# A change to a kernel

A Trainium2 kernel in raw Bass for eight cores. Each change is traced through the code before it is run; then its result is given, and at the end why.

## The inputs

The reference program's inputs, by name, type and shape, before any split over the cores:

~~~text
L0_attn_x: float32 [8, 512, 128]
L0_attn_Wq: float32 [128, 128]
L0_attn_bq: float32 [128]
L0_attn_Wk: float32 [128, 128]
L0_attn_bk: float32 [128]
L0_attn_Wv: float32 [128, 128]
L0_attn_bv: float32 [128]
L0_attn_Wo: float32 [128, 128]
L0_attn_bo: float32 [128]
L0_ffn_g1: float32 [128]
L0_ffn_be1: float32 [128]
L0_ffn_mix_w: float32 [128, 128]
L0_ffn_mix_b: float32 [128]
L0_ffn_g2: float32 [128]
L0_ffn_be2: float32 [128]
L0_ffn_router_w: float32 [128, 8]
L0_ffn_w1: float32 [8, 128, 512]
L0_ffn_b1: float32 [8, 512]
L0_ffn_w2: float32 [8, 512, 128]
L0_ffn_b2: float32 [8, 128]
L0_c: float32 [8, 128]
L0_wmod: float32 [128, 768]
L1_attn_phase: float32 [4, 128]
L1_attn_Wq: float32 [128, 512]
L1_attn_bq: float32 [512]
L1_attn_Wk: float32 [128, 512]
L1_attn_bk: float32 [512]
L1_attn_Wv: float32 [128, 512]
L1_attn_bv: float32 [512]
L1_attn_Wo: float32 [512, 128]
L1_attn_bo: float32 [128]
L1_ffn_Wqkv: float32 [6, 128, 3072]
L1_ffn_q_scale: float32 [6, 64]
L1_ffn_k_scale: float32 [6, 64]
L1_ffn_Wo: float32 [6, 1024, 128]
L1_ffn_ln_g: float32 [6, 128]
L1_ffn_ln_b: float32 [6, 128]
L1_ffn_W1: float32 [6, 128, 682]
L1_ffn_b1: float32 [6, 682]
L1_ffn_W2: float32 [6, 341, 128]
L1_ffn_b2: float32 [6, 128]
L1_c: float32 [8, 128]
L1_wmod: float32 [128, 768]
~~~

## The kernel

This version passes the check below. Parts that the changes do not touch are left out, as marked.

~~~python
from contextlib import ExitStack
import numpy as np
import concourse.bass as bass
from concourse import mybir
F32 = mybir.dt.float32
BF16 = mybir.dt.bfloat16
ACT = mybir.ActivationFunctionType
ALU = mybir.AluOpType
AX_X = mybir.AxisListType.X
CORES = 8
B, T, D = 1, 512, 128
P = 128
TT = T // P
# ... lines 14 to 16 left out
BANK = 512
NEG = -1e30
H0, HD0 = 16, 8
# ... lines 20 to 26 left out
def constants():
# ... lines 28 to 31 left out
    center = (np.eye(P) - 1.0 / P).astype(f)
    c["square"] = np.concatenate([center, mean, c["ident"]], 1)
    half = HD0 // 2
    inv = (1.0 / f(10000.0) ** (np.arange(0, HD0, 2, dtype=f) / f(HD0))).astype(f)
    ang = (np.arange(T, dtype=f)[:, None] * inv[None, :]).astype(f)
    d = np.arange(P) % HD0
# ... lines 38 to 44 stand in the diff
            pick[32 * part + h, h, :] = 1
    c["pick"] = pick.reshape(P, E0 * P)
    c["lower"] = np.broadcast_to(np.tril(np.ones((E0, E0), f), -1).reshape(1, -1), (P, E0 * E0)).copy()
    t = np.arange(P) % TB
    c["mask1"] = np.where(t[:, None] == t[None, :], 0, NEG).astype(f)
    q = (np.arange(P) % WIN)[:, None]
    k = np.arange(2 * WIN)[None, :]
    ok = (q <= k) & (q >= k - WIN)
    first = ok & ((np.arange(P)[:, None] >= 64) | (k >= WIN))
    c["mask2"] = np.concatenate([np.where(ok, 0, NEG), np.where(first, 0, NEG)], 1).astype(f)
    hf = np.arange(0, HD2, 2, dtype=f)
    inv = (1.0 / f(10000.0) ** (hf / f(HD2))).astype(f)
    tok = np.arange(T, dtype=f)
    ang = (tok[:, None] * inv[None, :]).astype(f)
    ang = np.concatenate([ang, ang], 1)
    base = ((hf + f(0.4 * HD2)) / f(1.4 * HD2)).astype(f)
    power = ((tok - T // 2) / f(WIN // 2)).astype(f)
    scale = (base[None, :] ** power[:, None]).astype(f)
    scale = np.concatenate([scale, scale], 1)
    sign = np.where(np.arange(HD2) < HD2 // 2, -1, 1).astype(f)
    cos, sin = np.cos(ang).astype(f), (np.sin(ang) * sign).astype(f)
    co = np.stack([cos * scale, cos / scale], 1).reshape(TT, P, 2, HD2).transpose(1, 0, 2, 3)
    si = np.stack([sin * scale, sin / scale], 1).reshape(TT, P, 2, HD2).transpose(1, 0, 2, 3)
# ... lines 68 to 85 left out
class Core:
# ... lines 87 to 91 left out
    def sb(self, ctx, name, shape, dt=F32):
        return ctx.enter_context(self.nc.sbuf_tensor(self.fresh(name), shape, dt))
    def ps(self, ctx, name, shape, dt=F32):
        return ctx.enter_context(self.nc.psum_tensor(self.fresh(name), shape, dt))
    def sem(self, name):
        return self.ctx.enter_context(self.nc.semaphore(name))
class Norm:
    def __init__(self, core, ctx, source, target, scale, shift, bank=None, work=None):
        self.S, self.source, self.target, self.scale, self.shift = core, source, target, scale, shift
        self.before = core.normed
# ... lines 102 to 118 left out
    def rstd(self, act, i):
# ... lines 120 to 123 left out
        act.activation(self.work[:, i, :], self.work[:, i, :], ACT.Exp, scale=-0.5).then_inc(self.S.norm_sems["rstd"], 1)
# ... lines 125 to 129 left out
        to = self.target(i)
# ... lines 131 to 133 left out
    def applied(self, eng, i):
        eng.wait_ge(self.S.norm_sems["applied"], self.count(i))
def half_of(x):
    return lambda i: x[:, 0, HT * i:HT * i + HT]
def modulation(core, pe, out, l, j):
    return pe.matmul(out, core.wmod[:, l, P * j:P * j + P], core.silu[:, l:l + 1], start=True, stop=True)
def finish_modulation(core, dve):
    S, raw = core, core.mod_raw
# ... lines 142 to 158 left out
def attention0(core, A, C, loads, load_mask):
    nc, S = core.nc, core
    names = ("projected rope_step split_step cast_step v_done v_ready spilled_q spilled_k score_done max_ready part_step "
             "mod_done mod_taken maxt_done rows_taken rows_ready gated st_done exp_done pv_done o_ready ot_done onorm_step of_done of_ready "
             "y_done zeroed ones_set ones_ready rows_cleared").split()
    sm = {n: core.sem("a0_" + n) for n in names}
    squares_loaded, cond_loaded, qk_loaded, vo_loaded, ident_loaded, silu_ready, first_mod_done = (
        core.sem(n) for n in ("squares_loaded", "cond_loaded", "qk_loaded", "vo_loaded", "ident_loaded", "silu_ready",
                              "first_mod_done"))
    x_loaded = [core.sem(f"x{i}_loaded") for i in range(HALVES)]
    rope_loaded = [core.sem(f"rope0_{n}_loaded") for n in ("cos", "sin")]
    first_wmod_loaded, wmod_loaded = core.sem("first_wmod_loaded"), [core.sem(f"wmod{l}_loaded") for l in range(2)]
    NS = H0 * TT
    QB = 4
    GH = 4
    NG = H0 // GH
    GS = GH * TT
    NP = 3
# ... lines 177 to 190 stand in the diff
        pt = core.sb(ctx, "a0_pt", [P, NPT, T])
        scratch = [nc.dram_tensor("a0_scratch_q", (NP, HD0, H0, T), BF16, kind="Internal").ap().rearrange("i d h t -> d i h t"),
                   nc.dram_tensor("a0_scratch_k", (HD0, NP, H0, T), BF16, kind="Internal").ap()]
        parts = core.sb(ctx, "a0_parts", [P, 2, NP, T], BF16)
        ones = core.sb(ctx, "a0_ones", [NP, T], BF16)
        qs = core.sb(ctx, "a0_stacked", [P, 2, H0, T], BF16)
        vv = core.sb(ctx, "a0_v", [P, TT, H0, 32])
        mx = core.sb(ctx, "a0_max", [P, NG, TT, GH])
        low = core.sb(ctx, "a0_low", [P, 2, TT, GH], BF16)
        rem = core.sb(ctx, "a0_rem", [P, TT, GH])
        mparts = core.sb(ctx, "a0_maxparts", [P, TT, NP, GH])
# ... lines 202 to 208 stand in the diff
        og = core.ps(ctx, "a0_og", [P, 2, BANK])
        t1 = core.ps(ctx, "a0_turned", [P, BANK])
        norm = Norm(core, ctx, half_of(S.xr), half_of(S.h), S.mod[:, 0, 1, 0:1], S.mod[:, 0, 0, 0:1],
                    ring[:, MAXB:MAXB + HALVES, :].rearrange("p i (s t) -> p i s t", s=2),
                    rest[:, 1, :].rearrange("p (i t) -> p i t", i=HALVES))
# ... lines 214 to 220 stand in the diff
            eng.wait_ge(*PART_READY[i][x])
            eng.dma_start(scratch[x][:, i].rearrange("d h t -> h d t"), parts[:, x, i, :]).then_inc(sm["spilled_k" if x else "spilled_q"], 16)
        def lay(eng, x, part):
            heads = HEADS[part]
            cols = slice(T * heads.start, T * heads.stop)
            to = qs[0:KR, x, heads, :].rearrange("p h t -> p (h t)")
            if x == 0:
                rows = scratch[x].rearrange("d i h t -> (i d) (h t)")[:, cols]
# ... lines 229 to 241 stand in the diff
            def _(pool):
                pool.memset(qs[P // 2:P, :, :, :].rearrange("p x h t -> p (x h t)").bitcast(F32), 0.0).then_inc(sm["rows_cleared"], 1)
                pool.wait_ge(sm["rows_cleared"], 1)
                pool.memset(vv[:, :, :, :].rearrange("p c h m -> p (c h m)"), 0.0).then_inc(sm["zeroed"], 1)
                pool.wait_ge(sm["zeroed"], 1)
# ... lines 247 to 252 stand in the diff
                for i in range(HALVES):
                    sp.dma_start(half_of(S.xr)(i), A["L0_attn_x"][0, :, HT * i:HT * i + HT]).then_inc(x_loaded[i], 16)
# ... lines 255 to 261 stand in the diff
                sp.dma_start(S.wmod[:, 0, FIRST:], A["L0_wmod"][:, FIRST:]).then_inc(wmod_loaded[0], 16)
                sp.dma_start(S.wmod[:, 1, :], A["L1_wmod"]).then_inc(wmod_loaded[1], 16)
                sp.wait_ge(sm["ones_set"], 1)
                sp.wait_ge(sm["rows_cleared"], 1)
                sp.dma_start(qs[KR:KM, 1, :, :], ones[:, :].unsqueeze(1).broadcast_to([NP, H0, T])).then_inc(sm["ones_ready"], 16)
                for i in range(NP):
                    for x in range(2):
                        spill(sp, x, i)
                sp.wait_ge(sm["spilled_q"], 16 * NP)
                for part in range(len(HEADS)):
                    lay(sp, 0, part)
                for g in range(NG):
                    sp.wait_ge(sm["rows_taken"], g + 1)
                    for i in range(NP):
                        sp.dma_start(qs[KR + i:KR + i + 1, 0, :, :].rearrange("p (j g) t -> p g j t", g=NG)[:, g, :, :],
                                     mb[GH * i:GH * (i + 1), g % 2, :]).then_inc(sm["rows_ready"], 16)
                loads(sp)
            @block.tensor
            def _(pe):
                def project(i, half):
                    w = S.wqk[:, P * i:P * i + P]
                    return pe.matmul(ring[:, i, HT * half:HT * half + HT], w, half_of(S.h)(half), start=True, stop=True)
                def values():
                    pe.wait_ge(vo_loaded, 2 * 16)
                    for c in range(TT):
                        mm = pe.matmul(t1[:, P * c:P * c + P], S.h[:, 0, P * c:P * c + P], S.wvo[:, 0:P], start=True, stop=True)
                    mm.then_inc(sm["v_done"], 1)
                def turn_maxima(g):
                    pe.wait_ge(sm["part_step"], 6 * (g + 1))
                    if g:
# ... lines 292 to 299 stand in the diff
                    tr.then_inc(sm["maxt_done"], 1)
                def turn_out(g):
# ... lines 302 to 308 stand in the diff
                def turn_normed():
                    pe.wait_ge(sm["onorm_step"], 2 * NG)
                    pe.wait_ge(sm["rows_taken"], NG)
                    for c in range(TT):
                        tr = pe.transpose(t1[:, P * c:P * c + P], on[:, c, :], S.ident[:, :])
                    tr.then_inc(sm["of_done"], 1)
                def project_out():
                    pe.wait_ge(sm["of_ready"], 1)
                    pe.matmul(t1[:, :], S.wvo[:, P:2 * P], of[:, :], start=True, stop=True).then_inc(sm["y_done"], 1)
                def largest(n):
                    g, c, j = max_of(n)
                    h = head(g, j)
# ... lines 321 to 338 stand in the diff
                                       start=True, stop=True)
                    mm.then_inc(sm["score_done"], 1)
                def scores(n):
                    g, c, j = head_of(n)
# ... lines 343 to 352 stand in the diff
                    elif n >= NS - LAG:
                        pe.wait_ge(sm["max_ready"], NS)
                    pe.matmul(ring[:, score_bank[n], :], qs[:, 1, head(g, j), P * c:P * c + P], qs[:, 0, head(g, j), :],
                              start=True, stop=True).then_inc(sm["st_done"], 1)
                def weighted(q):
                    g, c, _ = head_of(QB * q)
                    if q == 0:
                        pe.wait_ge(sm["v_ready"], 1)
                    if c == 0 and g == 1:
                        pe.wait_ge(sm["mod_taken"], 1)
                    if c == 0 and g >= 2:
                        pe.wait_ge(sm["o_ready"], g - 1)
                    for n in range(QB * q, QB * q + QB):
                        j = n % GH
                        pe.wait_ge(sm["exp_done"], n + 1)
                        pe.matmul(og[32 * j:32 * j + 32, g % 2, :], vv[:, c, head(g, j), :], pt[:, n % NPT, :],
# ... lines 369 to 377 left out
                for j in range(2):
                    mm = modulation(core, pe, first_mod[:, j:j + 1], 0, j)
                mm.then_inc(first_mod_done, 1)
                pe.wait_ge(qk_loaded, 16)
                for half in range(HALVES):
                    norm.applied(pe, half)
                    for i in range(2):
                        mm = project(i, half)
                        if half:
                            mm.then_inc(sm["projected"], 1)
                for i in range(2, 4):
                    for half in range(HALVES):
# ... lines 390 to 405 stand in the diff
                        if n % QB == QB - 1 and n > QB:
                            weighted(n // QB - 1)
                        if n % GS == 7 and n > GS:
                            turn_out(n // GS - 1)
                    if step >= GS and step % GS == 2 and step // GS <= NG:
                        turn_maxima(step // GS - 1)
                weighted(NS // QB - 1)
                turn_out(NG - 1)
# ... lines 414 to 416 left out
            def _(act):
                def exp(n):
# ... lines 419 to 421 left out
                    act.activation(pt[:, n % NPT, :], ring[:, score_bank[n], :], ACT.Exp, scale=float(HD0) ** -0.5).then_inc(sm["exp_done"], 1)
                def take_maxima(g):
                    act.wait_ge(sm["maxt_done"], g + 1)
                    if g >= 2:
                        act.wait_ge(sm["rows_ready"], (g - 1) * 16 * NP)
                    act.activation(mb[:, g % 2, :], t1[0:NP * GH, :], ACT.Identity).then_inc(sm["rows_taken"], 1)
                def copy_out(g):
                    act.wait_ge(sm["pv_done"], GS * (g + 1))
                    if g >= 2:
                        act.wait_ge(sm["ot_done"], g - 1)
                    act.activation(os_[:, g % 2, :], og[:, g % 2, :], ACT.Identity).then_inc(sm["o_ready"], 1)
                act.dma_start(S.square[:, 0:2, :].rearrange("p n m -> p (n m)"), C["square"][:, 0:2 * P]).then_inc(squares_loaded, 16)
# ... lines 434 to 439 left out
                for i in range(HALVES):
                    norm.square(act, i)
                act.wait_ge(S.constants_set, 2)
                for i in range(HALVES):
# ... lines 444 to 456 stand in the diff
                    lay(act, 1, part)
                for step in range(GS, NS + LAG):
                    if step % GS == 2 and step // GS <= NG:
                        take_maxima(step // GS - 1)
                    n = step - LAG
                    if n >= 0:
                        exp(n)
                        if n % GS == 4 and n > GS:
                            copy_out(n // GS - 1)
                copy_out(NG - 1)
                act.wait_ge(sm["of_done"], 1)
                act.activation(of[:, :], t1[:, :], ACT.Identity).then_inc(sm["of_ready"], 1)
            @block.vector
            def _(dve):
                def rope(i):
                    table, to = ((S.cos0, ta), (S.sin0, tb))[i % 2]
                    at = 2 * (i % 2) + i // 2
                    dve.wait_ge(sm["projected"], i + 1)
                    dve.wait_ge(rope_loaded[i % 2], 16 * (1 + i % 2))
                    dve.scalar_tensor_tensor(out=to[:, i // 2, :], in0=ring[:, i, :],
                                             scalar=S.wqk[:, 4 * P + at:4 * P + at + 1], in1=table[:, :],
                                             op0=ALU.add, op1=ALU.mult).then_inc(sm["rope_step"], 1)
                def add_parts(x):
                    dve.wait_ge(sm["rope_step"], 2 * x + 2)
                    dve.tensor_tensor(qk[:, x, :], ta[:, x, :], tb[:, x, :], ALU.add).then_inc(sm["split_step"], 1)
                def first_rest(x):
                    dve.wait_ge(sm["split_step"], SUM[x])
                    dve.wait_ge(sm["cast_step"], FIRST_PART[x])
                    dve.tensor_tensor(rest[:, x, :], qk[:, x, :], parts[:, x, 0, :], ALU.subtract).then_inc(sm["split_step"], 1)
                def last_part(x):
                    dve.wait_ge(sm["split_step"], REST[x])
                    dve.wait_ge(sm["cast_step"], SECOND_PART[x])
# ... lines 489 to 496 left out
                def maximum(n):
                    g, c, j = max_of(n)
                    dve.wait_ge(sm["score_done"], n + 1)
                    dve.tensor_reduce(mx[:, g, c, j:j + 1], ring[:, max_bank[n], :], AX_X, ALU.max,
                                      negate=True).then_inc(sm["max_ready"], 1)
                def split_maxima(g):
# ... lines 503 to 509 left out
                    dve.wait_ge(sm["max_ready"], GS * (g + 1))
# ... lines 511 to 518 left out
                def normalize(g):
# ... lines 520 to 522 left out
                    dve.reciprocal(rc[:, :, :], t[:, :, :, HD0]).then_inc(sm["onorm_step"], 1)
                    dve.wait_ge(sm["onorm_step"], 2 * g + 1)
                    dve.tensor_tensor(o, t[:, :, :, 0:HD0], rc[:, :, :].unsqueeze(3).broadcast_to([P, TT, GH, HD0]),
                                      ALU.mult).then_inc(sm["onorm_step"], 1)
# ... lines 527 to 539 left out
                rope(2)
                rope(3)
                add_parts(1)
                for x in range(2):
                    first_rest(x)
# ... lines 545 to 550 stand in the diff
                    if step % GS == GS - 1 and step < NS:
                        split_maxima(step // GS)
# ... lines 553 to 561 stand in the diff
                        dve.wait_ge(vo_loaded, 2 * 16)
                        dve.tensor_tensor(gated_bias[:, :], S.wvo[:, 2 * P:2 * P + 1], S.mod[:, 0, 2, :], ALU.mult).then_inc(sm["gated"], 1)
                        dve.wait_ge(sm["gated"], 1)
                        dve.tensor_scalar(S.xr[:, 0, :], S.xr[:, 0, :], gated_bias[:, 0:1], None, ALU.add).then_inc(sm["gated"], 1)
                normalize(NG - 1)
# ... lines 567 to 570 left out
def norms_and_mix(core, gb, gains, mix_w, mix_b, mix_loaded):
    nc, S = core.nc, core
    mixed, step, added = core.sem("mix_done"), core.sem("mix_step"), core.sem("mix_added")
    with ExitStack() as ctx:
# ... lines 575 to 579 left out
        with nc.Block() as block:
# ... lines 581 to 604 left out
            def _(dve):
                for k, norm in enumerate(norms):
# ... lines 607 to 613 left out
                    if k == 1:
                        for i in range(HALVES):
# ... lines 616 to 618 left out
                            dve.scalar_tensor_tensor(out=tmp[:, i, :], in0=pm[:, i, :], scalar=mix_b[:, 0:1], in1=n,
                                                     op0=ALU.add, op1=ALU.add).then_inc(step, 1)
                            dve.wait_ge(step, i + 1)
                            dve.tensor_tensor(h, h, tmp[:, i, :], ALU.add).then_inc(added, 1)
def experts_stage(core, attention, later_loads, cast, rw, b1, b2, low, loaded, w1, w2):
    nc, S = core.nc, core
    FC = F0 // P
    sm = {n: core.sem("ex_" + n) for n in ("logits biases_taken step route_exp turned taken zeroed h_done h_ready y_done c_done "
                                           "c_ready y_ready acc_ready summed").split()}
    ROUTE = 19
    with ExitStack() as ctx:
# ... lines 630 to 633 left out
        part = core.sb(ctx, "rt_part", [P, 2, TT, E0], BF16)
# ... lines 635 to 642 left out
        py = core.ps(ctx, "ex_py", [P, 2, BANK])
# ... lines 644 to 646 left out
        LOGITS = NB1 + NB2
        with nc.Block() as block:
# ... lines 649 to 652 left out
            def _(pe):
# ... lines 654 to 660 left out
                def turn():
                    pe.wait_ge(sm["step"], ROUTE)
# ... lines 663 to 672 left out
                def down(e):
                    if e >= 2:
                        pe.wait_ge(sm["y_ready"], e - 1)
                    for f in range(FC):
                        n = e * FC + f
                        pe.wait_ge(sm["h_ready"], n + 1)
                        mm = pe.matmul(py[:, e % 2, :], w2[:, e, f, :], hs[:, n % (2 * FC), :], start=(f == 0), stop=(f == FC - 1))
                    mm.then_inc(sm["y_done"], 1)
# ... lines 681 to 683 left out
                for c in range(TT):
                    mm = pe.matmul(pl[:, LOGITS + E0 * c:LOGITS + E0 * c + E0], S.n[:, 0, P * c:P * c + P], rw[:, :], start=True,
                                   stop=True)
                mm.then_inc(sm["logits"], 1)
# ... lines 688 to 697 left out
            def _(act):
# ... lines 699 to 705 left out
                def copy_weights(e):
# ... lines 707 to 709 left out
                    act.activation(cs[:, e % 2, :], pc[:, :], ACT.Identity).then_inc(sm["c_ready"], 1)
                act.wait_ge(sm["step"], 2)
# ... lines 712 to 717 left out
                act.activation(comb[:, :], pl[0:96, :], ACT.Identity).then_inc(sm["taken"], 1)
# ... lines 719 to 734 left out
            def _(dve):
                n = 0
                def ordered(ins):
                    nonlocal n
                    n += 1
                    ins.then_inc(sm["step"], 1)
                    dve.wait_ge(sm["step"], n)
# ... lines 742 to 794 left out
def ffn0(core, A, C, attention, layers):
    nc, S = core.nc, core
    with ExitStack() as ctx:
# ... lines 798 to 804 left out
        S.experts_loaded, gains, cast = core.sem("experts_loaded"), core.sem("gains_loaded"), core.sem("pick_loaded")
        def loads(sp):
# ... lines 807 to 813 left out
            sp.dma_start(low[:, :], C["lower"]).then_inc(router_loaded, 16)
# ... lines 815 to 819 left out
        def load_small(pool):
            pool.dma_start(S.pick[:, :, :].rearrange("p h m -> p (h m)"), C["pick"]).then_inc(cast, 16)
            pool.dma_start(S.identb[:, :], C["ident"]).then_inc(cast, 16)
# ... lines 823 to 827 left out
class Attention1:
    def __init__(self, core, ctx):
        self.core = core
        sb = lambda name, shape, dt=F32: core.sb(ctx, "a1_" + name, shape, dt)
# ... lines 832 to 847 left out
    def load_small(self, pool, A, C):
        pool.dma_start(self.mask[:, :], C["mask1"]).then_inc(self.small_loaded, 16)
# ... lines 850 to 854 left out
    def reduce_phase(self, dve):
# ... lines 856 to 867 left out
        for part in range(2):
# ... lines 869 to 879 left out
        dve.tensor_copy(self.mask4[:, :, :], self.mask[:, :].unsqueeze(1).broadcast_to([P, 4, P])).then_inc(self.mask_ready, 1)
# ... lines 881 to 883 left out
    def run(self):
        nc, S, me = self.core.nc, self.core, self
# ... lines 886 to 890 left out
        NB, GB = T // TB, 4
        NG = NB // GB
        ROWS = GB * TB // H1
        SCALE = float(HD1) ** -0.5
        PARTS = 2
        with ExitStack() as ctx:
# ... lines 897 to 902 left out
            ring = S.ps(ctx, "a1_ring", [P, 4, BANK])
# ... lines 904 to 910 left out
            with nc.Block() as block:
                def normalize(eng, g):
                    eng.wait_ge(sem["rtotals_ready"], g + 1)
                    if g >= 2:
                        eng.wait_ge(sem["weights_turned"], g - 1)
                    eng.tensor_tensor(pn[:, g % 2, :, :], pr[:, g % 2, :, :], rs[:, g % 2, :].unsqueeze(2).broadcast_to([P, GB, P]),
                                      ALU.mult).then_inc(sem["weights_ready" if g < NG - 1 else "last_weights_ready"], 1)
# ... lines 918 to 922 left out
                def _(pe):
# ... lines 924 to 929 left out
                    def values(g):
                        if g >= 2:
                            pe.wait_ge(sem["values_ready"], g - 1)
                        for i in range(GB):
                            t0 = TB * (GB * g + i)
                            for h in range(H1):
                                mm = pe.matmul(ring[TB * h:TB * h + TB, g % 2, P * i:P * i + P], S.h[:, 0, t0:t0 + TB],
                                               me.wv[:, HD1 * h:HD1 * h + HD1], start=True, stop=True)
                        mm.then_inc(sem["values_done"], 1)
                    def scores(g):
# ... lines 940 to 947 left out
                        for i in range(GB):
                            for part in range(PARTS):
                                mm = pe.matmul(ps[:, g % 2, P * i:P * i + P],
# ... lines 951 to 953 left out
                        mm.then_inc(sem["scored"], 1)
# ... lines 955 to 964 left out
                    def weigh(g):
# ... lines 966 to 970 left out
                        for i in range(GB):
                            mm = pe.matmul(to[:, P * i:P * i + P], vs[:, g, i, :], at[:, g % 2, i, :], start=True, stop=True)
                        mm.then_inc(sem["weighed"], 1)
                    def out(g):
                        pe.wait_ge(sem["output_ready"], g + 1)
                        to = py[:, ROWS * H1 * g:ROWS * H1 * (g + 1)] if g < NG - 1 else ps[:, 0, 0:ROWS * H1]
                        for j in range(H1):
                            mm = pe.matmul(to, me.wo[:, j, :], ot[:, j, :, ROWS * g:ROWS * (g + 1)], start=(j == 0),
                                           stop=(j == H1 - 1), skip_group_check=True)
                        mm.then_inc(sem["out_done"], 1)
# ... lines 981 to 1009 left out
                def _(act):
                    def queries(h):
                        act.wait_ge(sem["projected"], 2 * h + 1)
                        for part in range(PARTS):
                            act.activation(qp[:, part, :, h, :], ring[:, h % 2, :].rearrange("p (n t) -> p n t", t=TB),
                                           ACT.Identity, bias=tbias[:, part, h:h + 1],
                                           scale=trig[:, part, h:h + 1]).then_inc(sem["queries_ready"], 1)
                    def exp(g):
                        act.wait_ge(sem["centered"], g + 1)
                        act.activation(pr[:, g % 2, :, :], pr[:, g % 2, :, :], ACT.Exp, scale=SCALE).then_inc(sem["exp_done"], 1)
                    def take_turned(g):
# ... lines 1021 to 1023 left out
                        act.activation(at[:, g % 2, :, :].rearrange("p n (j q) -> p n j q", j=H1),
                                       ring[:, 2 + g % 2, :].rearrange("p (n q j) -> p n j q", n=GB, j=H1), ACT.Identity).then_inc(sem["turned_ready"], 1)
# ... lines 1026 to 1038 left out
                def _(dve):
# ... lines 1040 to 1054 left out
                    def add_bias(g):
                        dve.wait_ge(sem["values_done"], g + 1)
                        dve.tensor_tensor(vs[:, g, :, :], ring[:, g % 2, :].rearrange("p (n m) -> p n m", m=HD1),
                                          me.bv[:, :].unsqueeze(1).broadcast_to([P, GB, HD1]), ALU.add).then_inc(sem["values_ready"], 1)
# ... lines 1059 to 1089 left out
                    for g in range(NG):
                        dve.wait_ge(sem["out_done"], max(g + 1, NG - 1))
# ... lines 1092 to 1097 left out
HALF = P // 2
TILES = DEPTH * TT
PAIRS = TILES // 2
PAIR = 2 * P
FFC = 3
FF_ROWS = [P, P, DI - 2 * P]
# ... lines 1104 to 1108 left out
class LocalLayers:
    def __init__(self, core, ctx):
        self.core = core
        sb = lambda name, shape, dt=F32: core.sb(ctx, "la_" + name, shape, dt)
# ... lines 1113 to 1142 left out
    def load_first(self, sp, A, C):
        for i, n in enumerate(("cos2", "sin2")):
            sp.dma_start(self.rope[:, i, :, :, :].rearrange("p t k d -> p (t k d)"), C[n]).then_inc(self.loaded, 16)
# ... lines 1146 to 1148 left out
    def load_mask(self, pool, C):
        pool.dma_start(self.mask[:, :, :].rearrange("p n m -> p (n m)"), C["mask2"]).then_inc(self.mask_loaded, 16)
# ... lines 1151 to 1162 left out
    def run(self, A, result):
        nc, S, me = self.core.nc, self.core, self
# ... lines 1165 to 1173 left out
        LAYS = 2 * 16
        with ExitStack() as ctx:
# ... lines 1176 to 1208 left out
            with nc.Block() as block:
                @block.tensor
                def _(pe):
# ... lines 1212 to 1221 left out
                    def project(n, m, _):
# ... lines 1223 to 1234 left out
                        for half in range(2):
                            at = INNER * m + BANK * half
                            mm = pe.matmul(to[:, half, :], x, me.wqkv[:, w, at:at + BANK], start=True, stop=True)
                        mm.then_inc(sem["projected"], 1)
                    def values(n, _):
                        to = wide_bank("values", n)
                        x = half_shifted(xs(n // TT), P * (n % TT), P)
                        for half in range(2):
                            at = 2 * INNER + BANK * half
                            mm = pe.matmul(to[:, half, :], x, me.wqkv[:, layer_of(n) % 2, at:at + BANK],
                                           start=True, stop=True)
                        mm.then_inc(sem["v_done"], 1)
# ... lines 1247 to 1253 left out
                    def score(n, u, _):
# ... lines 1255 to 1259 left out
                        for p in range(NPAIR):
                            for w in (2 * u, 2 * u + 1):
                                r, at = HALF * (w % 2), P * i + WIN * w
                                mm = pe.matmul(to[r:r + HALF, HALF * p:HALF * p + HALF], qb[:, n % 2, p, w, :],
                                               kt[:, p, at:at + 2 * WIN], start=True, stop=True, skip_group_check=True)
                        mm.then_inc(sem["scored"], 1)
# ... lines 1266 to 1271 left out
                    def weigh(n, u, _):
                        to, keys = bank("weigh", n, u), KEYS[u]
                        if u == 0:
                            pe.wait_ge(laid[n % 2], LAYS * (n // 2 + 1))
# ... lines 1276 to 1278 left out
                        for p in range(NPAIR):
# ... lines 1280 to 1282 left out
                            for h in range(2):
# ... lines 1284 to 1286 left out
                                mm = pe.matmul(to[HD2 * h:HD2 * h + HD2, HALF * p:HALF * p + HALF], values, weights, start=True,
                                               stop=True, skip_group_check=True)
                        mm.then_inc(sem["weighed"], 1)
                    def out(n, _):
# ... lines 1291 to 1296 left out
                        for p in range(NPAIR):
                            mm = pe.matmul(to[:, 0:P], me.wo[:, layer_of(n) % 2, p, :], os_[:, n % 2, p, :], start=(p == 0),
                                           stop=(p == NPAIR - 1))
                        mm.then_inc(sem["out_done"], 1)
# ... lines 1301 to 1312 left out
                    def ff_up(b, c, _):
                        to, w, rows = bank("ff_up", b, c), b // 2 % 2, FF_ROWS[c]
# ... lines 1315 to 1320 left out
                    def ff_down(b, _):
                        to = bank("ff_down", b)
                        for c, rows in enumerate(FF_ROWS):
                            j, count = place[("ff_up", b, c)]
                            pe.wait_ge(moved[j], count)
                            mm = pe.matmul(to[:, 0:PAIR], me.w2[0:rows, b // 2 % 2, c, :], fs[0:rows, c, :], start=(c == 0),
                                           stop=(c == FFC - 1))
                        mm.then_inc(sem["ff_down"], 1)
# ... lines 1329 to 1365 left out
                def _(pool):
# ... lines 1367 to 1387 left out
                    def scale(n, m):
# ... lines 1389 to 1393 left out
                        pool.tensor_tensor(qkn[:, m, :].rearrange("p (h d) -> p h d", h=H2),
                                           t1[:, m, :].rearrange("p (h d) -> p h d", h=H2),
                                           rn[:, m, :].unsqueeze(2).broadcast_to([P, H2, HD2]), ALU.mult).then_inc(sem["scaled"], 1)
# ... lines 1397 to 1421 left out
                def _(act):
# ... lines 1423 to 1428 left out
                    def inverse_norms(n, m):
# ... lines 1430 to 1432 left out
                        act.activation(rn[:, m, :], ss[:, m, :], ACT.Ln, scale=LN_RANGE).then_inc(sem["ln_step"], 1)
# ... lines 1434 to 1448 left out
                    def take_k(n, g):
# ... lines 1450 to 1454 left out
                        act.activation(kt[:, 4 * g:4 * g + 4, at:at + P], mid[:, j, :].rearrange("p (a t) -> p a t", a=4),
                                       ACT.Identity).then_inc(moved[j], 1)
# ... lines 1457 to 1467 left out
                    def take_v(n):
                        act.wait_ge(sem["v_done"], n + 1)
                        if n >= 3:
                            act.wait_ge(laid[(n - 3) % 2], LAYS * ((n - 3) // 2 + 1))
# ... lines 1472 to 1474 left out
                        act.activation(vn[:, n % 4, :], wide[:, j, :, :].rearrange("p a b -> p (a b)"),
                                       ACT.Identity).then_inc(wide_moved[j], 1)
                    def take_weights(n, u, v):
# ... lines 1478 to 1481 left out
                        act.activation(pt[0:KEYS[u], u, NPAIR // 2 * v:NPAIR // 2 * v + NPAIR // 2, :],
                                       mid[0:KEYS[u], j, :].rearrange("p (a t) -> p a t", t=P), ACT.Identity).then_inc(moved[j], 1)
                    def take_weighed(n, u):
# ... lines 1485 to 1488 left out
                        act.activation(os_[:, n % 2, :, HALF * u:HALF * u + HALF], mid[:, j, :].rearrange("p (a t) -> p a t", t=HALF),
                                       ACT.Identity).then_inc(moved[j], 1)
# ... lines 1491 to 1494 left out
                    def ff_rstd(b):
# ... lines 1496 to 1501 left out
                        act.activation(fw[:, 1, :], fw[:, 1, :], ACT.Exp, scale=-0.5).then_inc(sem["ff_rstd"], 1)
                    def gelus(b):
                        act.preload_act_table_set("gelu_and_others")
                        for c, rows in enumerate(FF_ROWS):
# ... lines 1506 to 1510 left out
                            act.activation(fg[0:rows, c, :], mid[0:rows, j, 0:PAIR], ACT.Gelu,
                                           bias=me.b1[0:rows, b // 2 % 2, FFC + c:FFC + c + 1]).then_inc(sem["ff_gelu"], 1)
# ... lines 1513 to 1524 left out
                def _(dve):
# ... lines 1526 to 1591 left out
                    def ff_gate(b, c):
                        j, _ = place[("ff_up", b, c)]
                        rows = FF_ROWS[c]
# ... lines 1595 to 1668 left out
def program(nc, A, C, out):
    with ExitStack() as ctx:
        nc.disable_value_cache = True
        S = Core(nc, ctx)
        S.xr = S.sb(ctx, "xr", [P, B, T])
        S.xa = S.sb(ctx, "xa", [P, 2, T + 1])
        S.xb = S.sb(ctx, "xb", [P, T + 1])
        layers = LocalLayers(S, ctx)
        S.square = S.sb(ctx, "square", [P, 3, P])
        S.center, S.mean, S.ident = (S.square[:, i, :] for i in range(3))
        S.identb = S.sb(ctx, "identb", [P, P], BF16)
        S.mod = S.sb(ctx, "mod", [P, 2, 6, B])
        S.mod_raw = S.sb(ctx, "mod_raw", [P, 2, 6])
        S.gate_sign, S.gate_size = S.sb(ctx, "gate_sign", [P, 2]), S.sb(ctx, "gate_size", [P, 2])
        S.eps = S.sb(ctx, "eps", [P, 1])
        S.half_range = S.sb(ctx, "half_range", [P, 1])
        front = ctx.enter_context(ExitStack())
        S.h = S.sb(front, "h", [P, B, T])
        attention = Attention1(S, front)
        l0 = ctx.enter_context(ExitStack())
        S.n = S.sb(l0, "normed", [P, B, T])
        S.rope0 = S.sb(l0, "rope0", [P, 2, T])
# ... lines 1691 to 1697 stand in the diff
        S.normed = 0
        S.norm_sems = {n: S.sem("norm_" + n) for n in ("centered", "squared", "variance", "ln", "rstd", "scaled", "applied")}
        S.mod_step = S.sem("modulation_step")
        S.constants_set = S.sem("constants_set")
        ffn0(S, A, C, attention, layers)
        l0.close()
# ... lines 1704 to 1711 left out
PER_SEQUENCE = ("L0_attn_x", "conditions")
def kernel(**inputs):
# ... lines 1714 to 1719 left out
    for name in INPUTS:
        a = inputs[name]
        shape = (B,) + a.shape[1:] if name in PER_SEQUENCE else a.shape
        for core in range(CORES):
# ... lines 1724 to 1727 left out
        for core in range(CORES):
# ... lines 1729 to 1734 left out
~~~

## The check

Each version is built for the chip and then run in the instruction-level simulator with its race detector on. The run must end, and the outputs must be finite and agree with the reference within bounds. A version can fail by a data race, a semaphore race, a deadlock, NaN or inf, wrong values, a read of memory that it has not written, or a refusal by the build. The simulator fills memory that was never written with NaN and refuses most reads of bytes that still belong to an earlier tile.

## Change 1, to the kernel above

~~~diff
--- before.py
+++ after.py
@@ -38,7 +38,7 @@
     cos0 = np.cos(ang).astype(f).T[d % half].copy()
     sin0 = (np.sin(ang).astype(f).T[d % half] * np.where(d < half, -1, 1)[:, None]).astype(f)
     c["rope0"] = np.concatenate([cos0, sin0], 1)
-    c["first_heads"] = (np.arange(P) % 32 < HD0).astype(f)[:, None].copy()
+    c["row_heads"] = (np.arange(P)[:, None] % 32 // HD0 == np.arange(2)).astype(f)
     pick = np.zeros((P, E0, P), f)
     for part in range(3):
         for h in range(E0):
@@ -177,14 +177,13 @@
     KR = NP * NP * HD0
     KM = KR + NP
     NPT = 3 * QB
-    LAG = GS + 8
+    ROW, EARLY = 32, 2 * GS
+    LAG = EARLY - 4
     RING, MAXB = 5, 3
-    ROW = 32
-    max_bank = [n % (RING if n < GS else MAXB) for n in range(NS)]
+    max_bank = [n % (RING if n < LAG else MAXB) for n in range(NS)]
     score_bank = [MAXB + n % (RING - MAXB) for n in range(NS - LAG)]
     score_bank += [n % RING for n in range(LAG)]
     HEADS = [slice(0, H0 // 2), slice(H0 // 2, H0)]
-    LAYS = [1, NP]
     stacked = [[core.sem(f"a0_stacked_{'qk'[x]}{part}") for part in range(len(HEADS))] for x in range(2)]
     with ExitStack() as ctx:
         ta, tb, qk, rest = (core.sb(ctx, "a0_" + n, [P, 2, T]) for n in ("ta", "tb", "qk", "rest"))
@@ -202,7 +201,7 @@
         rc = core.sb(ctx, "a0_rsum", [P, TT, GH])
         gated_bias = core.sb(ctx, "a0_gated_bias", [P, 1])
         cond = core.sb(ctx, "cond", [P, 2])
-        first_queries = ta[:, 0, :]
+        masked = [ta[:, g, :] for g in range(2)]
         on = tb[:, 0, :].rearrange("p (c m) -> p c m", c=TT)
         of, os_, mb = ta[:, 0, :], qk, parts[0:NP * GH, 0, 0:2, :]
         ring = core.ps(ctx, "a0_ring", [P, RING, BANK])
@@ -214,7 +213,7 @@
         first_mod = og[:, 1, 0:2]
         FIRST = 2 * P
         SUM, REST, LAST_PART = [1, 2], [3, 4], [5, 6]
-        MASKED, FIRST_PART, SECOND_PART = 1, [2, 3], [4, 5]
+        MASKED, FIRST_PART, SECOND_PART = [1, 6], [2, 3], [4, 5]
         PART_READY = [[(sm["cast_step"], n) for n in FIRST_PART], [(sm["cast_step"], n) for n in SECOND_PART],
                       [(sm["split_step"], n) for n in LAST_PART]]
         def spill(eng, x, i):
@@ -229,13 +228,12 @@
                 eng.dma_start(to, rows.unsqueeze(1).broadcast_to([NP * HD0, NP, rows.shape[1]])).then_inc(stacked[x][part], 16)
             else:
                 rows = scratch[x].rearrange("d i h t -> (d i) (h t)")[:, cols]
-                for i in range(NP):
-                    eng.dma_start(to[NP * HD0 * i:NP * HD0 * (i + 1), :], rows).then_inc(stacked[x][part], 16)
+                eng.dma_start(to, rows.unsqueeze(0).broadcast_to([NP, NP * HD0, rows.shape[1]])).then_inc(stacked[x][part], 16)
         with nc.Block() as block:
             def head_of(n):
                 return n // GS, n // GH % TT, n % GH
             def max_of(n):
-                return head_of(n) if n < GS else (n // GS, n % TT, n // TT % GH)
+                return head_of(n) if n < EARLY else (n // GS, n % TT, n // TT % GH)
             def head(g, j):
                 return GH * j + g
             @block.gpsimd
@@ -247,6 +245,9 @@
                 pool.memset(vv[:, :, :, HD0:HD0 + 1].rearrange("p c h m -> p c (h m)"), 1.0).then_inc(sm["zeroed"], 1)
                 pool.wait_ge(sm["projected"], 1)
                 pool.dma_start(S.ident, C["ident"]).then_inc(ident_loaded, 16)
+                for part in range(len(HEADS)):
+                    for x in range(2):
+                        pool.wait_ge(stacked[x][part], 16)
                 load_mask(pool)
             @block.sync
             def _(sp):
@@ -255,7 +256,7 @@
                 sp.dma_start(S.wqk[:, :], A["L0_attn_qk"]).then_inc(qk_loaded, 16)
                 for i in range(2):
                     sp.dma_start(S.rope0[:, i, :], C["rope0"][:, T * i:T * i + T]).then_inc(rope_loaded[i], 16)
-                sp.dma_start(S.first_heads[:, :], C["first_heads"]).then_inc(rope_loaded[1], 16)
+                sp.dma_start(S.row_heads[:, :], C["row_heads"]).then_inc(rope_loaded[1], 16)
                 sp.wait_ge(first_wmod_loaded, 16)
                 sp.dma_start(S.wvo[:, :], A["L0_attn_vo"]).then_inc(vo_loaded, 16)
                 sp.dma_start(S.bv0[:, :], across(A["L0_attn_bv"])).then_inc(vo_loaded, 16)
@@ -292,8 +293,8 @@
                         pe.wait_ge(sm["rows_taken"], g)
                     else:
                         pe.wait_ge(sm["v_ready"], 1)
-                    if g >= 2:
-                        pe.wait_ge(sm["onorm_step"], 2 * (g - 1))
+                    if g >= 3:
+                        pe.wait_ge(sm["onorm_step"], 2 * (g - 2))
                     for c in range(TT):
                         tr = pe.transpose(t1[0:NP * GH, P * c:P * c + P], mparts[:, c, :, :].rearrange("p i j -> p (i j)"),
                                           S.ident[:, :])
@@ -302,7 +303,7 @@
                     pe.wait_ge(sm["o_ready"], g + 1)
                     if g:
                         pe.wait_ge(sm["onorm_step"], 2 * g)
-                    pe.wait_ge(sm["rows_taken"], min(g + 2, NG))
+                    pe.wait_ge(sm["rows_taken"], min(g + 3, NG))
                     for c in range(TT):
                         tr = pe.transpose(t1[:, P * c:P * c + P], os_[:, g % 2, P * c:P * c + P], S.ident[:, :])
                     tr.then_inc(sm["ot_done"], 1)
@@ -321,18 +322,14 @@
                     if n == 0:
                         pe.wait_ge(sm["rope_step"], 4)
                         pe.wait_ge(sm["split_step"], SUM[1])
-                        pe.wait_ge(sm["cast_step"], MASKED)
-                    if n == GS:
-                        pe.wait_ge(sm["ones_ready"], 16)
-                    if n in (GS, GS + 2 * TT):
-                        for x in range(2):
-                            pe.wait_ge(stacked[x][h // (H0 // 2)], 16 * LAYS[x])
+                    if n < EARLY and n % GS == 0:
+                        pe.wait_ge(sm["cast_step"], MASKED[g])
                     before = [m for m in range(n) if max_bank[m] == max_bank[n]]
                     if before:
                         pe.wait_ge(sm["max_ready"], before[-1] + 1)
-                    if n < GS:
+                    if n < EARLY:
                         rows = slice(ROW * j, ROW * j + ROW)
-                        mm = pe.matmul(ring[:, max_bank[n], :], first_queries[rows, P * c:P * c + P], qk[rows, 1, :],
+                        mm = pe.matmul(ring[:, max_bank[n], :], masked[g][rows, P * c:P * c + P], qk[rows, 1, :],
                                        start=True, stop=True)
                     else:
                         mm = pe.matmul(ring[:, max_bank[n], :], qs[:, 0, h, P * c:P * c + P], qs[:, 1, h, :],
@@ -343,10 +340,11 @@
                     if n % GS == 0:
                         pe.wait_ge(sm["rows_ready"], (g + 1) * 16 * NP)
                     if n == 0:
-                        pe.wait_ge(sm["max_ready"], GS)
+                        pe.wait_ge(sm["max_ready"], LAG)
+                        pe.wait_ge(sm["ones_ready"], 16)
                         for part in range(2):
                             for x in range(2):
-                                pe.wait_ge(stacked[x][part], 16 * LAYS[x])
+                                pe.wait_ge(stacked[x][part], 16)
                     before = [m for m in range(n) if score_bank[m] == score_bank[n]]
                     if before:
                         pe.wait_ge(sm["exp_done"], before[-1] + 1)
@@ -390,16 +388,16 @@
                         mm = project(i, half)
                     mm.then_inc(sm["projected"], 1)
                 values()
+                for l in range(2):
+                    pe.wait_ge(wmod_loaded[l], 16)
+                    for j in range(2 if l == 0 else 0, 6):
+                        mm = modulation(core, pe, og[:, 1, 6 * l + j:6 * l + j + 1], l, j)
+                mm.then_inc(sm["mod_done"], 1)
                 for step in range(NS + LAG):
                     if step < NS:
                         largest(step)
                     if step == GS:
                         pe.wait_ge(ident_loaded, 16)
-                        for l in range(2):
-                            pe.wait_ge(wmod_loaded[l], 16)
-                    if GS < step <= GS + 10:
-                        l, j = divmod(step - GS + 1, 6)
-                        modulation(core, pe, og[:, 1, 6 * l + j:6 * l + j + 1], l, j).then_inc(sm["mod_done"], 1)
                     n = step - LAG
                     if n >= 0:
                         scores(n)
@@ -444,13 +442,14 @@
                     norm.rstd(act, i)
                 act.wait_ge(rope_loaded[1], 2 * 16)
                 act.wait_ge(sm["split_step"], SUM[0])
-                act.activation(first_queries, qk[:, 0, :], ACT.Identity, scale=S.first_heads[:, 0:1]).then_inc(sm["cast_step"], 1)
+                act.activation(masked[0], qk[:, 0, :], ACT.Identity, scale=S.row_heads[:, 0:1]).then_inc(sm["cast_step"], 1)
                 for x in range(2):
                     act.wait_ge(sm["split_step"], SUM[x])
                     act.activation(parts[:, x, 0, :], qk[:, x, :], ACT.Identity).then_inc(sm["cast_step"], 1)
                 for x in range(2):
                     act.wait_ge(sm["split_step"], REST[x])
                     act.activation(parts[:, x, 1, :], rest[:, x, :], ACT.Identity).then_inc(sm["cast_step"], 1)
+                act.activation(masked[1], qk[:, 0, :], ACT.Identity, scale=S.row_heads[:, 1:2]).then_inc(sm["cast_step"], 1)
                 act.wait_ge(sm["rows_cleared"], 1)
                 act.wait_ge(sm["spilled_k"], 16 * NP)
                 for part in range(len(HEADS)):
@@ -545,6 +544,8 @@
                 for x in range(2):
                     last_part(x)
                 add_bias()
+                dve.wait_ge(sm["mod_done"], 1)
+                dve.tensor_copy(S.mod_raw[:, :, :].rearrange("p l j -> p (l j)")[:, 2:12], og[:, 1, 2:12]).then_inc(sm["mod_taken"], 1)
                 for step in range(NS + LAG):
                     if step < NS:
                         maximum(step)
@@ -553,9 +554,6 @@
                     n = step - LAG
                     if n >= GS and n % GS == 10:
                         normalize(n // GS - 1)
-                    if step == GS + 14:
-                        dve.wait_ge(sm["mod_done"], 10)
-                        dve.tensor_copy(S.mod_raw[:, :, :].rearrange("p l j -> p (l j)")[:, 2:12], og[:, 1, 2:12]).then_inc(sm["mod_taken"], 1)
                     if step == NS + 2:
                         dve.wait_ge(sm["mod_taken"], 1)
                         finish_modulation(core, dve)
@@ -1691,7 +1689,7 @@
         S.cos0, S.sin0 = S.rope0[:, 0, :], S.rope0[:, 1, :]
         S.pick = S.sb(l0, "pick", [P, E0, P], BF16)
         S.bv0 = S.sb(l0, "bv0", [P, P])
-        S.first_heads = S.sb(l0, "first_heads", [P, 1])
+        S.row_heads = S.sb(l0, "row_heads", [P, 2])
         S.wqk = S.sb(l0, "a0_wqk", [P, 4 * P + 4])
         S.wvo = S.sb(l0, "a0_wvo", [P, 2 * P + 1])
         S.silu, S.wmod = S.sb(l0, "cond_silu", [P, 2]), S.sb(l0, "wmod", [P, 2, 6 * P])
~~~

### Trace

1. Hunks in order.
   - `first_heads` becomes `row_heads`, 128×2.
   - `EARLY = 32`, `LAG = 28` (was 24); `max_bank` switches at 28; `LAYS` goes.
   - `masked` is `ta[:, 0]` and `ta[:, 1]`; `MASKED = [1, 6]`.
   - The K `lay` becomes one broadcast DMA.
   - `max_of` switches order at 32.
   - Pool waits on `stacked` before `load_mask`.
   - SP loads `row_heads`.
   - `turn_maxima` and `turn_out` change their `t1` waits.
   - `largest` drops the `ones_ready` and `stacked` waits; `scores(0)` takes over `ones_ready`.
   - Modulation moves ahead of the step loop on PE and DVE, with one `mod_done` increment.
   - ACT adds the `masked[1]` activation.

2. Constants: NS=64, GS=16, NG=4, KR=72, KM=75. `row_heads[p,g]` is `p % 32 // 8 == g`. `head(g,j)=4j+g` starts at partition 32j+8g, so `masked[g][rows]` keeps exactly that head. The comparison of [128,1] with [2] gives [128,2], matching the tile. The SP DMA writes it under `rope_loaded[1]`, and ACT waits for 32 first. The mask is right for g=0 and g=1.

3. Does `masked[1]` overwrite live data? `ta[:,1]` is written by `rope(2)` and read by `add_parts(1)`, which raises `split_step` to 2. ACT has waited for `REST[1]`=4. The cast order is masked0 (1), parts (2,3), rests (4,5), masked1 (6); `largest(16)` waits for 6. `of` takes `ta[:,0]` only at the end. `os_` takes `qk` at ACT step 48, after `pv_done` 16, which PE raises at step 47, past the early matmuls. These aliases hold.

4. Ring banks. `largest(27)` uses bank 2, 28 uses bank 1 (before: 26), 29 uses bank 2 (27), 30 uses bank 0 (25). Each waits for `max_ready` of its predecessor, so row tiles do not meet in one bank. `scores(0)` takes bank 3 after `max_ready` 28; from maximum 28 on, only banks 0–2 are used. `scores(36)` runs at step 64 with `max_ready` 64 required. Score 39 returns to bank 3 after `exp_done` 35. No bank is shared unsafely.

5. Lay of K: the source becomes [3,24,4096], the destination [72,4096], with row 24i+(d i), as the three old DMAs placed it. The Q side already takes a three-dimensional source for this destination. Each `stacked` semaphore now totals 16, and PE and Pool wait for 16.

6. Operands of `largest(32)`: all of `qs` for head 2. PE passed the four `stacked` waits and `ones_ready` at step 28. Rows 72–74 of Q for g=2 are still zero from the memset, since their DMA needs `rows_taken` 3, after step 50. g=3 is likewise filled after step 66. The maxima are unshifted.

7. `t1` order on PE: maxima 0 (18), 1 (34), 2 (50), out 0 (51), maxima 3 (66), out 1 (67), out 2 (83), out 3. Out 0 waits for `rows_taken` 3; maxima 3 waits for `onorm_step` 2, the end of `normalize(0)` at DVE step 54; out 1 waits for `rows_taken` 4; out 2 for `onorm_step` 4. Maxima 2 has only maxima 1 before it, covered by `rows_taken` 2. Each reader is finished.

8. Cycles? `scores(0)`, step 28, needs `rows_ready` 48, which needs ACT's take 0 at step 18, fed by PE step 18 and DVE step 15. `scores(16)`, step 44, needs take 1 at 34; `scores(32)`, step 60, take 2 at 50; `scores(48)`, step 76, take 3 at 66. `copy_out(0)` at 48 precedes out 0 at 51. Pool's new waits delay only `load_mask`, and the laid DMAs do not need it. No cycle appears.

9. Modulation: ten matmuls write `og[:,1,2:12]`; PE has already waited for the norm built from `first_mod`. Their weights are issued by SP without needing PE. DVE copies after `mod_done` 1; `weighted` for g=1 still waits for `mod_taken`. The last matmul carries the increment, and the Trainium skill's TensorE page says matmuls finish in order.

10. The removed `stacked` waits in `largest(16)`: did they guard anything besides `qs`? `mb` is `parts[0:NP * GH, 0, 0:2, :]`, so `mb[:,0]` is `parts[0:12, 0, 0, :]`. `spill(sp, 0, 0)` reads `parts[:, 0, 0, :]` by DMA and increments `spilled_q`. ACT writes that memory in `take_maxima(0)` at step 18. Before the change, PE at step 16 waited for `stacked[0][0]`; that DMA was issued after SP's `wait_ge(sm["spilled_q"], 16 * NP)`, so `maxt_done` carried the order to ACT.

11. What carries it now? `take_maxima(0)` waits for `maxt_done` 1 only. PE's `turn_maxima(0)` waits for `part_step` 6 and `v_ready`; among its earlier waits are `max_ready`, `cast_step` 6, `ident_loaded` and `wmod_loaded`. None follows `spilled_q`. DVE's chain comes from early scores in `masked` and `qk`, not from laid rows. The PE waits on `stacked[0]` come at step 28, ten steps too late.

12. Could ACT's own `wait_ge(sm["spilled_k"], 16 * NP)` close it? SP issues q0, k0, q1, k1, q2, k2, and `spilled_k` counts only K. The Trainium skill's DMA page (DMA: Bandwidth & Descriptors) says completion is not FIFO per issuing engine and names the completion semaphore as the author's ordering. It does grant that within one queue of one engine a later completion implies an earlier descriptor has finished reading, which may save the bytes on silicon, but that is not a wait on q0. By semaphores, q0's read and ACT's write are unordered. `take_maxima(1)` at step 34 is safe, since PE has passed step 28.

13. Left-out lines 503–509 and 511–518 belong to `split_maxima`; the printed lines give no `spilled_q` wait there. Lines 419–421 belong to `exp`, which first runs at step 28.

14. Weighing: masks, banks, `t1` waits, counts and progress hold. The one open place is `mb[:,0]` against the first Q spill, whose order went with the moved `stacked` waits. The forecast is a data race on `parts`; the doubt is whether the detector credits queue order behind `spilled_k`.

Verdict before the run: it fails with a data race (chance of passing: 36 in 100).

### Result

The version passed the check. It also gave the right result on a Trainium2 chip.

## Why change 1 passed

A near version deadlocked:

~~~text
DeadlockException: Deadlock detected!
simulate(): machine quiescent with 29 timeline(s) still parked — deadlock:
  core 0 I-1062: parked on SemWait { wait: SyncWait { sync_type: semaphore, id: 133, ant_name: Some("a0_score_done"), wait_mode: sem_ge_imm, wait_value: Some(52), wait_reg: None }, receive_overhead_ns: 7 }
  core 0 I-110: parked on SemWait { wait: SyncWait { sync_type: semaphore, id: 139, ant_name: Some("a0_rows_taken"), wait_mode: sem_ge_imm, wait_value: Some(3), wait_reg: None }, receive_overhead_ns: 0 }
[cut]
~~~

From that version to this one:

~~~diff
--- before.py
+++ after.py
@@ -294,6 +294,6 @@
                     else:
                         pe.wait_ge(sm["v_ready"], 1)
-                    if g >= 2:
-                        pe.wait_ge(sm["onorm_step"], 2 * (g - 1))
+                    if g >= 3:
+                        pe.wait_ge(sm["onorm_step"], 2 * (g - 2))
                     for c in range(TT):
                         tr = pe.transpose(t1[0:NP * GH, P * c:P * c + P], mparts[:, c, :, :].rearrange("p i j -> p (i j)"),
@@ -304,5 +304,5 @@
                     if g:
                         pe.wait_ge(sm["onorm_step"], 2 * g)
-                    pe.wait_ge(sm["rows_taken"], min(g + 2, NG))
+                    pe.wait_ge(sm["rows_taken"], min(g + 3, NG))
                     for c in range(TT):
                         tr = pe.transpose(t1[:, P * c:P * c + P], os_[:, g % 2, P * c:P * c + P], S.ident[:, :])
~~~

The riskiest place is the order of the `t1` users on PE. With `LAG` 28, `turn_maxima(2)` runs at step 50 and `turn_out(0)` at step 51 (n = 23), and DVE reaches `normalize(0)` only at step 54 (n = 26).

The near version made `turn_maxima(2)` wait for `onorm_step` 2. That count needs `normalize(0)`, which DVE reaches only after `maximum(51)` to `maximum(54)`. Those need `largest(51)` to `largest(54)`, which PE had not issued. The message fits: a wait for `a0_score_done` 52 is `maximum(51)` with PE stopped after `largest(50)`, and `a0_rows_taken` 3 is SP's wait for g = 2. PE's own parked wait is cut, but the diff changes only two waits, and `turn_out(0)` at step 51 comes after `largest(51)`. Of the two, only the one in `turn_maxima(2)` can hold PE between `largest(50)` and `largest(51)`.

Here `if g >= 3:` with `2 * (g - 2)` lets maxima 2 go, protected by `rows_taken` 2. Maxima 3, at 66, waits for `onorm_step` 2, available from DVE step 54. `min(g + 3, NG)` makes `turn_out(0)` wait for `rows_taken` 3, so it cannot overwrite maxima 2 before ACT copies them. ACT's take 2 needs only `maxt_done` 3 and `rows_ready` 48, so nothing circles back. The rule comes from the code: a wait may only name work reachable before it in every engine's order.

The trace in hindsight. Steps 10 and 11 state true facts: the moved `stacked` waits did carry this order, and the waits listed in step 11 do not. Step 12 went wrong in concluding that the read and the write are unordered, and 14 built its forecast on that. The first Q spill reads `parts[:, 0, 0, :]` and `take_maxima(0)` writes it, but ACT has passed `act.wait_ge(sm["spilled_k"], 16 * NP)`. The step had quoted the DMA page's guarantee (on one queue of one engine, a later completion means the earlier read is finished) and then set it aside as no wait. The hazard is only a write after a read. All spills go from `sp`, with the same shape, and k2 is issued after q0 and q1. Sixteen heads or 128 partitions give both the same 16 engines, so 48 on `spilled_k` covers those reads. That the detector accepts the order for this reason is likely; the message does not say.

Step 7 counted the `t1` waits correctly, but step 8 never put the new 3 in `turn_out(0)` or the `onorm_step` wait into its cycle search, although both are the change's main progress risk.

To carry over. When a lag between pipelined stages changes, list the new step order of every user of a shared PSUM tile and check each wait both for the last reader and for reachability. For a buffer that DMAs only read, a later completion on the same queue and the same engines can cover the earlier reads.
